# GNN kernel: ordering among the Pool engine's setup instructions, and standalone semaphore increments after several Pool and Vector waits

A Trainium2 kernel in raw Bass, reviewed for correctness before it was run.

## The reference

~~~python
import numpy as np
import jax
import jax.numpy as jnp
def _softmax(x, axis=-1):
    return jax.nn.softmax(x, axis=axis)
def _gelu(x):
    return jax.nn.gelu(x, approximate=True)
def _silu(x):
    return jax.nn.silu(x)
def _sigmoid(x):
    return jax.nn.sigmoid(x)
def _layernorm(x, axis=-1, eps=1e-05):
    m = jnp.mean(x, axis=axis, keepdims=True)
    v = jnp.var(x, axis=axis, keepdims=True)
    return (x - m) / jnp.sqrt(v + eps)
def _scatter_add(tgt, idx, src, axis=0):
    return tgt.at[idx].add(src)
def _segment_sum(src, seg, n):
    return jax.ops.segment_sum(src, seg, n)
kernel_name = 'mk_gnn_preln_d2_gnn_r8_8d78fa'
def setup_inputs(seed: int=0):
    np.random.seed(seed)
    _w = jnp.asarray
    def _rec_inputs():
        import jax
        import jax.numpy as jnp
        _gk = jax.random.key(seed)
        x = -0.0003713 + 1 * jax.random.normal(jax.random.fold_in(_gk, 1), (12500, 128), jnp.float32)
        src = jax.random.randint(jax.random.fold_in(_gk, 2), (200000,), 0, 12500, jnp.int32)
        dst = jnp.minimum((12500 * jax.random.uniform(jax.random.fold_in(_gk, 3), (200000,)) ** 2.0).astype(jnp.int32), 99999)
        _o = jnp.argsort(dst, stable=True)
        src = src[_o]
        dst = dst[_o]
        edge_attr_128 = 5.93493e-05 + 1.00006 * jax.random.normal(jax.random.fold_in(_gk, 12), (200000, 128), jnp.float32)
        edge_attr_64 = -5.16925e-05 + 1.00005 * jax.random.normal(jax.random.fold_in(_gk, 13), (200000, 64), jnp.float32)
        return (x, src, dst, edge_attr_128, edge_attr_64)
    x, src, dst, edge_attr_128, edge_attr_64 = _rec_inputs()
    def _L0_gnn_setup():
        import jax, jax.numpy as jnp
        import numpy as np
        N_NODES = 12500
        N_EDGES = 200000
        IN_DIM = 128
        OUT_DIM = 128
        EDGE_DIM = 64
        key = jax.random.key(seed)
        ks = jax.random.split(key, 8)
        x = jax.random.normal(ks[0], (N_NODES, IN_DIM), dtype=jnp.float32)
        edge_index = jax.random.randint(ks[1], (2, N_EDGES), 0, N_NODES, dtype=jnp.int64)
        edge_attr = jax.random.normal(ks[2], (N_EDGES, EDGE_DIM), dtype=jnp.float32)
        s_self = 1.0 / np.sqrt(IN_DIM)
        s_neigh = 1.0 / np.sqrt(OUT_DIM)
        s_edge = 1.0 / np.sqrt(EDGE_DIM)
        s_fin = 1.0 / np.sqrt(2 * OUT_DIM)
        W_self = jax.random.uniform(ks[3], (OUT_DIM, IN_DIM), jnp.float32, -s_self, s_self)
        W_neigh = jax.random.uniform(ks[4], (OUT_DIM, OUT_DIM), jnp.float32, -s_neigh, s_neigh)
        W_edge = jax.random.uniform(ks[5], (OUT_DIM, EDGE_DIM), jnp.float32, -s_edge, s_edge)
        W_final = jax.random.uniform(ks[6], (OUT_DIM, 2 * OUT_DIM), jnp.float32, -s_fin, s_fin)
        b_final = jax.random.uniform(ks[7], (OUT_DIM,), jnp.float32, -s_fin, s_fin)
        return {'x': x, 'edge_index': edge_index, 'edge_attr': edge_attr, 'W_self': W_self, 'W_neigh': W_neigh, 'W_edge': W_edge, 'W_final': W_final, 'b_final': b_final}
    _L0_gnn_all = _L0_gnn_setup()
    _L0_gnn_in = {k: v for k, v in _L0_gnn_all.items() if k in ('W_self', 'W_neigh', 'W_edge', 'W_final', 'b_final')}
    del _L0_gnn_all
    def _L1_gnn_setup():
        import jax, jax.numpy as jnp
        import numpy as np
        N_NODES = 6250
        N_EDGES = 75000
        HIDDEN = 128
        N_GRAPHS = 32
        key = jax.random.key(seed)
        ks = jax.random.split(key, 8)
        x = jax.random.normal(ks[0], (N_NODES, HIDDEN), dtype=jnp.float32)
        edge_index = jax.random.randint(ks[1], (2, N_EDGES), 0, N_NODES, dtype=jnp.int64)
        edge_attr = jax.random.normal(ks[2], (N_EDGES, HIDDEN), dtype=jnp.float32)
        u = jax.random.normal(ks[3], (N_GRAPHS, HIDDEN), dtype=jnp.float32)
        batch = jax.random.randint(ks[4], (N_NODES,), 0, N_GRAPHS, dtype=jnp.int64)
        s1 = 1.0 / np.sqrt(2 * HIDDEN)
        s2 = 1.0 / np.sqrt(HIDDEN)
        W1 = jax.random.uniform(ks[5], (2 * HIDDEN, HIDDEN), jnp.float32, -s1, s1)
        b1 = jnp.zeros((HIDDEN,), jnp.float32)
        W2 = jax.random.uniform(ks[6], (HIDDEN, HIDDEN), jnp.float32, -s2, s2)
        b2 = jnp.zeros((HIDDEN,), jnp.float32)
        return {'x': x, 'edge_index': edge_index, 'edge_attr': edge_attr, 'u': u, 'batch': batch, 'W1': W1, 'b1': b1, 'W2': W2, 'b2': b2}
    _L1_gnn_all = _L1_gnn_setup()
    _L1_gnn_in = {k: v for k, v in _L1_gnn_all.items() if k in ('u', 'W1', 'b1', 'W2', 'b2')}
    del _L1_gnn_all
    return {'x': x, 'src': src, 'dst': dst, 'edge_attr_128': edge_attr_128, 'edge_attr_64': edge_attr_64, 'L0_gnn_W_self': _L0_gnn_in['W_self'], 'L0_gnn_W_neigh': _L0_gnn_in['W_neigh'], 'L0_gnn_W_edge': _L0_gnn_in['W_edge'], 'L0_gnn_W_final': _L0_gnn_in['W_final'], 'L0_gnn_b_final': _L0_gnn_in['b_final'], 'L1_gnn_u': _L1_gnn_in['u'], 'L1_gnn_W1': _L1_gnn_in['W1'], 'L1_gnn_b1': _L1_gnn_in['b1'], 'L1_gnn_W2': _L1_gnn_in['W2'], 'L1_gnn_b2': _L1_gnn_in['b2']}
def reference(x, src, dst, edge_attr_128, edge_attr_64, L0_gnn_W_self, L0_gnn_W_neigh, L0_gnn_W_edge, L0_gnn_W_final, L0_gnn_b_final, L1_gnn_u, L1_gnn_W1, L1_gnn_b1, L1_gnn_W2, L1_gnn_b2):
    import jax
    import jax.numpy as jnp
    def _L0_gnn_ref(x, edge_index, edge_attr, W_self, W_neigh, W_edge, W_final, b_final):
        import jax, jax.numpy as jnp
        import numpy as np
        N_NODES = 12500
        N_EDGES = 200000
        IN_DIM = 128
        OUT_DIM = 128
        EDGE_DIM = 64
        dst = edge_index[1]
        num_nodes = x.shape[0]
        out_self = x @ W_self.T
        edge_projected = edge_attr @ W_edge.T
        aggregated = jax.ops.segment_sum(edge_projected, dst, num_segments=num_nodes)
        degree = jax.ops.segment_sum(jnp.ones((dst.shape[0],), x.dtype), dst, num_segments=num_nodes)
        degree = jnp.clip(degree, 1.0)
        aggregated = aggregated / degree[:, None]
        out_neigh = aggregated @ W_neigh.T
        h_combined = jnp.concatenate([out_self, out_neigh], axis=1)
        return h_combined @ W_final.T + b_final
    def _L1_gnn_ref(x, edge_index, edge_attr, u, batch, W1, b1, W2, b2):
        import jax, jax.numpy as jnp
        import numpy as np
        N_NODES = 6250
        N_EDGES = 75000
        HIDDEN = 128
        N_GRAPHS = 32
        col = edge_index[1]
        agg = jax.ops.segment_sum(edge_attr, col, num_segments=x.shape[0])
        combined = jnp.concatenate([x, agg], axis=1)
        h = jax.nn.relu(combined @ W1 + b1)
        return h @ W2 + b2
    edge_index = jnp.stack([src, dst])
    batch0 = jnp.zeros((12500,), jnp.int32)
    h = jnp.maximum(_layernorm(x, axis=-1), 0.0)
    x = x + _L0_gnn_ref(h, edge_index, edge_attr_64, L0_gnn_W_self, L0_gnn_W_neigh, L0_gnn_W_edge, L0_gnn_W_final, L0_gnn_b_final)
    h = jnp.maximum(_layernorm(x, axis=-1), 0.0)
    x = x + _L1_gnn_ref(h, edge_index, edge_attr_128, L1_gnn_u, batch0, L1_gnn_W1, L1_gnn_b1, L1_gnn_W2, L1_gnn_b2)
    return x
_drawn_inputs = setup_inputs
def setup_inputs(seed=0):
    import zlib
    import numpy as np
    out = dict(_drawn_inputs(seed))
    spreads = {'L1_gnn_b1': (0.0, 0.1), 'L1_gnn_b2': (0.0, 0.1)}
    factors = {}
    for name, (base, spread) in spreads.items():
        noise = np.random.default_rng([zlib.crc32(name.encode()), seed]).standard_normal(out[name].shape)
        drawn = base * np.exp(spread * noise) if base else spread * noise
        out[name] = jnp.asarray(drawn.astype(out[name].dtype))
    for name, factor in factors.items():
        out[name] = (out[name] * factor).astype(out[name].dtype)
    return out
~~~

## The kernel before

This version failed with a data race:

~~~text
RaceCondition: Serialization hazard (Pool instruction with Q7 core 4 writing SBUF partitions 64-79 then Pool instruction with Q7 core 0 writing SBUF partitions 64-79): the earlier instruction is Pool instruction #11 and engine Pool is only synchronized with Pool instructions through #9 when the current instruction issues; two Q7 cores both reading, or both writing, the same 16 SBUF partitions at the same time can corrupt data and hang the Pool engine (seen on trn2 hardware). Make the Pool engine wait for the earlier instruction's completion before it issues the current one.
Earlier instruction:
I-245 :  PL TensorScalarAffineSelect out=[dt.float32@ident_set:[[128, 128], [1, 128]]] in=[R[Pool_val_1065353216_246], dt.float32@ident_set:[[128, 128], [1, 128]]] base=0 pattern=[[-1, 128]] channel_multiplier=1 compare_op=AluOpType.not_equal fill_value=nan  update:S[s_const]++1
Current instruction:
I-248 :  PL Memset out=[dt.float32@w_c_set+8384:[[129, 1], [1, 1]]] mode=Const constant=1065353216  update:S[s_const]++1
~~~

~~~python
from contextlib import ExitStack
import concourse.bass as bass
from concourse import mybir
F32 = mybir.dt.float32
BF16 = mybir.dt.bfloat16
I32 = mybir.dt.int32
ALU = mybir.AluOpType
ACT = mybir.ActivationFunctionType
AX = mybir.AxisListType
DVE_ONLY = [mybir.EngineType.DVE]
P = 128
EPS = 1e-5
def build_gnn(nc, x, dst, edge_attr_128, edge_attr_64, W_self, W_neigh, W_edge, W_final, b_final,
              W1, b1, W2, b2, out):
    N, D = x.shape
    E = dst.shape[0]
    D64 = edge_attr_64.shape[1]
    WIN = 32
    TPQ = P // WIN
    QE = TPQ * P
    PLW = 96
    TILES = -(-E // P)
    QUADS = -(-E // QE)
    QPC = 2
    SLOTS = 4
    QPI = QPC * SLOTS
    TURNS = E // (QE * QPI)
    TPC = QPC * TPQ
    VQ = (TURNS + 1) * QPI
    VC = VQ // QPC
    LQ = QUADS - TURNS * QPI
    TAIL_E = E - (QUADS - 1) * QE
    assert VQ - QUADS == 1 and LQ % QPC == 1
    TR = -(-TILES // P)
    TABLE = VQ * TPQ
    NT = -(-N // P)
    GN = 4
    GROUPS = -(-NT // GN)
    NPAD = GROUPS * GN * P
    LAST_N = N - (NT - 1) * P
    PAIRS = TURNS + 1
    assert PAIRS * 2 == NT
    GEN_PASSES = -(-N // WIN)
    assert GEN_PASSES * WIN + PLW <= NPAD
    with ExitStack() as ctx:
        def sb(name, shape, dt=F32):
            return ctx.enter_context(nc.sbuf_tensor(name, shape, dt))
        def psum(name, shape):
            return ctx.enter_context(nc.psum_tensor(name, shape, F32))
        def sem(name):
            return ctx.enter_context(nc.semaphore(name))
        agg = sb("agg", [P, 2, NPAD])
        x0 = sb("x0", [P, GROUPS * GN, D])
        ring128 = sb("ring128", [P, SLOTS, TPC, D])
        ring64 = sb("ring64", [P, SLOTS, TPC, D64])
        rel = sb("rel", [P, TABLE])
        rowpos = sb("rowpos", [P, VQ])
        base_f = sb("base_f", [1, VQ])
        base_i = sb("base_i", [1, VQ], I32)
        onehot = sb("onehot", [P, 2, TPC, WIN])
        place = sb("place", [P, 2, QPC, PLW])
        part = sb("part", [P, 2, 200])
        xn = sb("xn", [P, 2, D])
        xb = sb("xb", [P, 2, D])
        hn = sb("hn", [P, 2, D])
        hT = sb("hT", [P, 2, P])
        w_a = sb("w_a", [P, D])
        w_c = sb("w_c", [D64 + 1, D + 1])
        w1a = sb("w1a", [P, D])
        w1b = sb("w1b", [P, D])
        w2 = sb("w2", [P, D])
        b0_bc = sb("b0_bc", [P, D])
        b2_bc = sb("b2_bc", [P, D])
        b1_col = sb("b1_col", [P, 1])
        ident = sb("ident", [P, P])
        ones_f = sb("ones_f", [P, P])
        ones_h = sb("ones_h", [P, 1], BF16)
        iota_win = sb("iota_win", [P, PLW])
        row_in_win = sb("row_in_win", [P, 1])
        eps = sb("eps", [P, 1])
        bn = sb("bn", [P, GN, 6])
        mv = sb("mv", [P, GN, 2])
        std = sb("std", [P, GN])
        rstd = sb("rstd", [P, GN])
        nmr = sb("nmr", [P, GN])
        deg = sb("deg", [P, GN])
        rdeg = sb("rdeg", [P, GN])
        chk = sb("chk", [P, 16])
        viol = sb("viol", [P, 16])
        nviol = sb("nviol", [P, 1])
        gen = sb("gen", [P, 1])
        fast = sb("fast", [P, 1])
        step = sb("step", [P, 1])
        npass = sb("npass", [1, 1], I32)
        flat = x0[:, :, :].rearrange("p t f -> p (t f)")
        TW = TR * P
        dst_i = flat[:, 0:TW].bitcast(I32).rearrange("p (c e) -> p c e", c=TR)
        dst_f = flat[:, TW:2 * TW].rearrange("p (c e) -> p c e", c=TR)
        dst_t = flat[:, 2 * TW:3 * TW]
        first = flat[:, 3 * TW:4 * TW]
        first_off = flat[:, 4 * TW:5 * TW]
        place_off = flat[:, 5 * TW:6 * TW]
        wbase = 6 * TW
        ws_raw = flat[:, wbase:wbase + D]
        wn_raw = flat[:, wbase + D:wbase + 2 * D]
        wf_raw = flat[:, wbase + 2 * D:wbase + 4 * D]
        wfT = flat[:, wbase + 4 * D:wbase + 6 * D].rearrange("p (h o) -> p h o", h=2)
        t1 = flat[:, wbase + 6 * D:wbase + 7 * D]
        we_raw = flat[:, wbase + 7 * D:wbase + 7 * D + D64]
        assert wbase + 8 * D <= NPAD
        r128 = ring128[:, :, :, :].rearrange("p s t f -> p (s t f)")
        GW = GN * P
        stage64 = r128[:, 0:GW]
        h2 = r128[:, GW:2 * GW].rearrange("p (t f) -> p t f", t=GN)
        h2T = r128[:, 2 * GW:3 * GW]
        hid = r128[:, 3 * GW:4 * GW]
        x1b = r128[:, 4 * GW:5 * GW].rearrange("p (t f) -> p t f", t=GN)
        y = r128[:, 5 * GW:7 * GW].rearrange("p (b t f) -> p b t f", b=2, t=GN)
        ps_part = psum("ps_part", [P, 2, 512])
        ps_win = psum("ps_win", [P, 2, 512])
        ps_x = psum("ps_x", [P, 4, 512])
        ps_tp, ps_self, ps_out = ps_x[:, 0, :], ps_x[:, 1, :], ps_x[:, 2, :]
        ps_nb, ps_t2, ps_hid = ps_part, ps_win[:, 0, :], ps_win[:, 1, :]
        s_const = sem("s_const")
        s_dve = sem("s_dve")
        s_dst_clear = sem("s_dst_clear")
        s_dst = sem("s_dst")
        s_w = sem("s_w")
        s_wps = sem("s_wps")
        s_wsb = sem("s_wsb")
        s_dstT = sem("s_dstT")
        s_dst_t = sem("s_dst_t")
        s_bcast = sem("s_bcast")
        s_viol = sem("s_viol")
        s_nviol = sem("s_nviol")
        s_npass = sem("s_npass")
        s_clear = sem("s_clear")
        s_load = [sem(f"s_load{i}") for i in range(SLOTS)]
        s_tailz = sem("s_tailz")
        s_onehot = sem("s_onehot")
        s_mm = sem("s_mm")
        s_evac = sem("s_evac")
        s_placed = sem("s_placed")
        s_added = sem("s_added")
        s_pass = sem("s_pass")
        s_xload = sem("s_xload")
        s_bn = sem("s_bn")
        s_mv = sem("s_mv")
        s_std = sem("s_std")
        s_rstd = sem("s_rstd")
        s_nmr = sem("s_nmr")
        s_h = sem("s_h")
        s_tp = sem("s_tp")
        s_ht = sem("s_ht")
        s_self = sem("s_self")
        s_xb = sem("s_xb")
        s_x0 = sem("s_x0")
        s_stage = sem("s_stage")
        s_nb = sem("s_nb")
        s_deg = sem("s_deg")
        s_x1 = sem("s_x1")
        s_bn2 = sem("s_bn2")
        s_mv2 = sem("s_mv2")
        s_std2 = sem("s_std2")
        s_rstd2 = sem("s_rstd2")
        s_nmr2 = sem("s_nmr2")
        s_h2 = sem("s_h2")
        s_t2 = sem("s_t2")
        s_h2t = sem("s_h2t")
        s_hid = sem("s_hid")
        s_hr = sem("s_hr")
        s_o = sem("s_o")
        s_x1b = sem("s_x1b")
        s_y = sem("s_y")
        s_store = [sem(f"s_store{i}") for i in range(2)]
        C_MM, C_EVAC, C_PLACED, C_ADDED = QPI, 2, 2 * QPC, 2
        XL = 16 * (PAIRS + 1)
        block = ctx.enter_context(nc.Block())
        def passes(eng):
            eng.wait_ge(s_npass, 1)
            return eng.value_load(npass[0:1, 0:1], min_val=1, max_val=GEN_PASSES)
        def passes_total(eng):
            return eng.value_load(npass[0:1, 0:1], min_val=1, max_val=GEN_PASSES) * VQ + C_ADDED
        @block.sync
        def _(sp):
            sp.wait_ge(s_dst_clear, 1)
            full = (TR - 1) * P * P
            rows = (E - full) // P
            sp.dma_start(dst_i[:, 0:TR - 1, :],
                         dst[0:full].rearrange("(c r e) -> r c e", c=TR - 1, r=P)).then_inc(s_dst, 16)
            sp.dma_start(dst_i[0:rows, TR - 1, :],
                         dst[full:full + rows * P].rearrange("(r e) -> r e", e=P)).then_inc(s_dst, 16)
            sp.dma_start(dst_i[rows:rows + 1, TR - 1, 0:E - full - rows * P],
                         dst[full + rows * P:E].rearrange("(r e) -> r e", r=1)).then_inc(s_dst, 16)
            for tile, src in ((ws_raw, W_self), (wn_raw, W_neigh), (wf_raw, W_final), (we_raw, W_edge),
                              (w1a[:], W1[0:D, :]), (w1b[:], W1[D:2 * D, :]), (w2[:], W2),
                              (b0_bc[:], b_final.partition_broadcast(P)), (b2_bc[:], b2.partition_broadcast(P)),
                              (b1_col[:], b1.rearrange("(p o) -> p o", o=1))):
                sp.dma_start(tile, src).then_inc(s_w, 16)
            def load(slot, edge0):
                n = TPC * P
                sp.dma_start(ring128[:, slot, :, :], edge_attr_128[bass.ds(edge0, n), :].rearrange(
                    "(t p) f -> p t f", p=P)).then_inc(s_load[slot], 16)
                sp.dma_start(ring64[:, slot, :, :], edge_attr_64[bass.ds(edge0, n), :].rearrange(
                    "(t p) f -> p t f", p=P)).then_inc(s_load[slot], 16)
            with sp.Fori(0, passes(sp)) as p:
                with sp.Fori(0, TURNS) as it:
                    for c in range(SLOTS):
                        sp.wait_ge(s_mm, p * VQ + it * QPI + (QPC * c + QPC))
                        load(c, it * (QPI * QE) + c * TPC * P)
                        if c == 2:
                            sp.wait_ge(s_x0, p * PAIRS + it + 1)
                            sp.dma_start(xn[:, :, :], x[bass.ds(it * (2 * P), 2 * P), :].rearrange(
                                "(j p) f -> p j f", p=P)).then_inc(s_xload, 16)
                for c in range(SLOTS):
                    if c < SLOTS - 1:
                        sp.wait_ge(s_mm, p * VQ + (TURNS * QPI + QPC * c + QPC))
                        load(c, TURNS * QPI * QE + c * TPC * P)
                    else:
                        sp.wait_ge(s_tailz, p + 1)
                        e0 = (QUADS - 1) * QE
                        whole = TAIL_E // P
                        for ring, src in ((ring128, edge_attr_128), (ring64, edge_attr_64)):
                            sp.dma_start(ring[:, c, 0:whole, :], src[e0:e0 + whole * P, :].rearrange(
                                "(t p) f -> p t f", p=P)).then_inc(s_load[c], 16)
                            sp.dma_start(ring[0:TAIL_E - whole * P, c, whole, :],
                                         src[e0 + whole * P:E, :]).then_inc(s_load[c], 16)
                    if c == 2:
                        sp.wait_ge(s_x0, p * PAIRS + PAIRS)
                        n0 = (NT - 2) * P
                        sp.dma_start(xn[:, 0, :], x[n0:n0 + P, :]).then_inc(s_xload, 16)
                        sp.dma_start(xn[0:LAST_N, 1, :], x[n0 + P:N, :]).then_inc(s_xload, 16)
            with sp.Fori(0, GROUPS // 2) as it:
                for u in range(2):
                    sp.wait_ge(s_y, 2 * it + (u + 2))
                    sp.dma_start(out[bass.ds((2 * it + u) * GW, GW), :].rearrange("(j p) f -> p j f", p=P),
                                 y[:, u, :, :]).then_inc(s_store[u], 16)
            g = GROUPS - 1
            sp.wait_ge(s_y, GROUPS + 1)
            for j in range(GN):
                n0 = (g * GN + j) * P
                if n0 < N:
                    n = min(P, N - n0)
                    sp.dma_start(out[n0:n0 + n, :], y[0:n, 0, j, :]).then_inc(s_store[0], 16)
            sp.wait_ge(s_store[0], 16 * (GROUPS // 2 + NT - g * GN))
            sp.wait_ge(s_store[1], 16 * (GROUPS // 2))
        @block.gpsimd
        def _(pool):
            nc.gpsimd.memset(ident[:], 0.0).then_inc(s_const, 1)
            nc.gpsimd.memset(ones_f[:], 1.0).then_inc(s_const, 1)
            nc.gpsimd.memset(ones_h[:], 1.0).then_inc(s_const, 1)
            nc.gpsimd.memset(eps[:], EPS).then_inc(s_const, 1)
            nc.gpsimd.memset(w_c[:], 0.0).then_inc(s_const, 1)
            pool.wait_ge(s_const, 5)
            nc.gpsimd.affine_select(out=ident[:], in_=ident[:], compare_op=ALU.not_equal, fill=1.0, base=0,
                                    pattern=[[-1, P]], channel_multiplier=1).then_inc(s_const, 1)
            nc.gpsimd.memset(w_c[D64:D64 + 1, D:D + 1], 1.0).then_inc(s_const, 1)
            nc.gpsimd.iota(iota_win[:], pattern=[[1, PLW]], base=0, channel_multiplier=0,
                           allow_small_or_imprecise_dtypes=True).then_inc(s_const, 1)
            for q in range(TPQ):
                nc.gpsimd.iota(row_in_win[q * WIN:(q + 1) * WIN, :], pattern=[[0, 1]], base=0,
                               channel_multiplier=1, allow_small_or_imprecise_dtypes=True).then_inc(s_const, 1)
            nc.gpsimd.memset(agg[:, 1, :], 0.0).then_inc(s_clear, 1)
            def bias_sum(n, landed):
                pool.wait_ge(s_xload, landed)
                pool.wait_ge(s_x0, n + 1)
                nc.gpsimd.tensor_tensor(xb[:, :, :], xn[:, :, :],
                                        b0_bc[:, :].unsqueeze(1).to_broadcast([P, 2, D]), ALU.add).then_inc(s_xb, 1)
            pool.wait_ge(s_w, 160)
            with pool.Fori(0, passes(pool)) as p:
                with pool.Fori(0, TURNS) as it:
                    bias_sum(p * PAIRS + it, p * XL + it * 16 + 16)
                pool.wait_ge(s_mm, p * VQ + VQ)
                whole = TAIL_E // P
                nc.gpsimd.memset(ring128[:, SLOTS - 1, whole:TPQ, :], 0.0)
                nc.gpsimd.memset(ring64[:, SLOTS - 1, whole:TPQ, :], 0.0).then_inc(s_tailz, 1)
                bias_sum(p * PAIRS + (PAIRS - 1), p * XL + XL)
            def stage(g):
                pool.wait_ge(s_nb, g + 1)
                nc.gpsimd.tensor_copy(stage64[0:D64 + 1, :], agg[0:D64 + 1, 1, bass.ds(g * GW, GW)]).then_inc(s_stage, 1)
            def add_b2(g):
                pool.wait_ge(s_x1, g + 2)
                pool.wait_ge(s_y, g + 1)
                nc.gpsimd.tensor_tensor(x1b, x0[:, bass.ds(g * GN, GN), :],
                                        b2_bc[:, :].unsqueeze(1).to_broadcast([P, GN, D]), ALU.add).then_inc(s_x1b, 1)
            pool.wait_ge(s_added, passes_total(pool))
            stage(0)
            with pool.Fori(0, GROUPS - 1) as g:
                stage(g + 1)
                add_b2(g)
            add_b2(GROUPS - 1)
        @block.tensor
        def _(pe):
            pe.wait_ge(s_const, 12)
            pe.wait_ge(s_dve, 1)
            for c in range(TR):
                last = nc.tensor.transpose(ps_x[:, c // 4, (c % 4) * P:(c % 4 + 1) * P], dst_f[:, c, :], ident[:])
            last.then_inc(s_dstT, 1)
            pe.wait_ge(s_w, 160)
            for h in range(2):
                last = nc.tensor.transpose(ps_part[:, 0, h * P:(h + 1) * P], wf_raw[:, h * P:(h + 1) * P], ident[:])
            last.then_inc(s_wps, 1)
            pe.wait_ge(s_wsb, 1)
            nc.tensor.matmul(ps_part[:, 1, 0:D], ws_raw, wfT[:, 0, :], start=True, stop=True)
            nc.tensor.matmul(ps_part[:, 1, D:2 * D], wn_raw, wfT[:, 1, :], start=True, stop=True).then_inc(s_wps, 1)
            pe.wait_ge(s_wsb, 2)
            nc.tensor.matmul(ps_part[0:D64, 0, 0:D], we_raw, t1, start=True, stop=True).then_inc(s_wps, 1)
            pe.wait_ge(s_dst_t, 1)
            for b in range(4):
                w = TW // 4
                last = nc.tensor.matmul(ps_x[:, b, 0:w], ones_f[0:1, :], dst_t[0:1, b * w:(b + 1) * w],
                                        start=True, stop=True)
            last.then_inc(s_bcast, 1)
            pe.wait_ge(s_viol, 1)
            nc.tensor.matmul(ps_x[:, 3, 0:1], ones_f[:], nviol[:], start=True, stop=True).then_inc(s_nviol, 1)
            pe.wait_ge(s_clear, 3)
            pe.wait_ge(s_wsb, 3)
            pe.sem_inc(s_mm, C_MM)
            pe.sem_inc(s_placed, C_PLACED)
            def window_sums(slot, q, k, chunk, landed):
                if q == 0:
                    pe.wait_ge(s_load[slot], landed)
                    pe.wait_ge(s_onehot, chunk + 1)
                buf = q % 2
                pe.wait_ge(s_evac, k + 1)
                oh = onehot[:, slot % 2, :, :]
                for t in range(TPQ):
                    rows = slice(t * WIN, (t + 1) * WIN)
                    nc.tensor.matmul(ps_part[rows, buf, 0:D], oh[:, q * TPQ + t, :],
                                     ring128[:, slot, q * TPQ + t, :], start=True, stop=True, tile_position=(0, t * WIN))
                for t in range(TPQ):
                    rows = slice(t * WIN, (t + 1) * WIN)
                    nc.tensor.matmul(ps_part[rows, buf, D:D + D64], oh[:, q * TPQ + t, :],
                                     ring64[:, slot, q * TPQ + t, :], start=True, stop=True, tile_position=(0, t * WIN))
                halves = oh[:, q * TPQ:(q + 1) * TPQ, :].rearrange("p t n -> p (t n)").bitcast(BF16)
                nc.tensor.matmul(ps_part[:, buf, D + D64:D + D64 + 1],
                                 halves.rearrange("p (n h) -> p n h", h=2)[:, :, 1], ones_h[:],
                                 start=True, stop=True).then_inc(s_mm, 1)
            def place_sums(slot, q, k):
                buf = q % 2
                pe.wait_ge(s_evac, k + (1 + C_EVAC))
                pe.wait_ge(s_added, k + 1)
                rhs = place[:, slot % 2, q, :]
                nc.tensor.matmul(ps_win[:, buf, 0:PLW], part[:, buf, 0:D], rhs, start=True, stop=True)
                nc.tensor.matmul(ps_win[0:D64 + 1, buf, PLW:2 * PLW], part[:, buf, D:D + D64 + 1], rhs,
                                 start=True, stop=True).then_inc(s_placed, 1)
            def self_part(step_, n):
                if step_ == 0:
                    pe.wait_ge(s_h, n + 1)
                    for j in range(2):
                        last = nc.tensor.transpose(ps_tp[:, j * P:(j + 1) * P], hn[:, j, :], ident[:])
                    last.then_inc(s_tp, 1)
                else:
                    pe.wait_ge(s_ht, n + 1)
                    pe.wait_ge(s_x0, n + 1)
                    for j in range(2):
                        last = nc.tensor.matmul(ps_self[:, j * D:(j + 1) * D], hT[:, j, :], w_a[:], start=True, stop=True)
                    last.then_inc(s_self, 1)
            def edge_turn(p, it, quads, last):
                k0 = p * VQ + it * QPI
                for i in range(quads):
                    slot, q = i // QPC, i % QPC
                    uses = p * (TURNS + 1) + it
                    landed = uses * 32 + 32
                    if slot == SLOTS - 1:
                        landed = landed + p * 32 + (32 if last else 0)
                    window_sums(slot, q, k0 + i, p * VC + it * SLOTS + slot, landed)
                    if i:
                        place_sums((i - 1) // QPC, (i - 1) % QPC, k0 + i - 1)
                    if i == 3:
                        self_part(0, p * PAIRS + it)
                    if i == 5:
                        self_part(1, p * PAIRS + it)
                place_sums((quads - 1) // QPC, (quads - 1) % QPC, k0 + quads - 1)
            with pe.Fori(0, passes(pe)) as p:
                with pe.Fori(0, TURNS) as it:
                    edge_turn(p, it, QPI, False)
                edge_turn(p, TURNS, LQ, True)
                pe.wait_ge(s_added, p * VQ + (QUADS + C_ADDED))
                pe.sem_inc(s_mm, 1)
                pe.sem_inc(s_placed, 1)
            pe.sem_inc(s_nb, 1)
            pe.sem_inc(s_o, 1)
            pe.wait_ge(s_added, passes_total(pe))
            def neigh(g):
                pe.wait_ge(s_stage, g + 1)
                pe.wait_ge(s_x1, g + 1)
                for j in range(GN):
                    o = (j % 2) * (D + 1)
                    last = nc.tensor.matmul(ps_nb[:, j // 2, o:o + D + 1], stage64[0:D64 + 1, j * P:(j + 1) * P], w_c[:],
                                            start=True, stop=True)
                last.then_inc(s_nb, 1)
            def layer1(g, more):
                pe.wait_ge(s_h2, g + 1)
                pe.wait_ge(s_h2t, g + 1)
                for j in range(GN):
                    last = nc.tensor.transpose(ps_t2[:, j * P:(j + 1) * P], h2[:, j, :], ident[:])
                last.then_inc(s_t2, 1)
                if more:
                    neigh(g + 1)
                pe.wait_ge(s_hr, g + 1)
                nc.tensor.matmul(ps_hid, w1b[:], agg[:, 0, bass.ds(g * GW, GW)], start=True, stop=False)
                pe.wait_ge(s_h2t, g + 2)
                nc.tensor.matmul(ps_hid, w1a[:], h2T, start=False, stop=True).then_inc(s_hid, 1)
                pe.wait_ge(s_hr, g + 2)
                pe.wait_ge(s_y, g + 1)
                for j in range(GN):
                    last = nc.tensor.matmul(ps_out[:, j * D:(j + 1) * D], hid[:, j * P:(j + 1) * P], w2[:],
                                            start=True, stop=True)
                last.then_inc(s_o, 1)
            neigh(0)
            with pe.Fori(0, GROUPS - 1) as g:
                layer1(g, True)
            layer1(GROUPS - 1, False)
        @block.scalar
        def _(act):
            act.sem_inc(s_evac, C_EVAC)
            act.wait_ge(s_wps, 1)
            nc.scalar.copy(wfT, ps_part[:, 0, 0:2 * P].rearrange("p (h o) -> p h o", h=2)).then_inc(s_wsb, 1)
            act.wait_ge(s_wps, 2)
            nc.scalar.copy(w_a[:], ps_part[:, 1, 0:D])
            nc.scalar.copy(t1, ps_part[:, 1, D:2 * D]).then_inc(s_wsb, 1)
            act.wait_ge(s_wps, 3)
            act.wait_ge(s_const, 12)
            nc.scalar.copy(w_c[0:D64, 0:D], ps_part[0:D64, 0, 0:D]).then_inc(s_wsb, 1)
            def evacuate(q, k):
                buf = q % 2
                act.wait_ge(s_mm, k + (1 + C_MM))
                act.wait_ge(s_placed, k + (C_PLACED - 1))
                nc.scalar.copy(part[:, buf, 0:D + D64 + 1], ps_part[:, buf, 0:D + D64 + 1]).then_inc(s_evac, 1)
            def ln1(step_, n):
                if step_ == 0:
                    act.wait_ge(s_mv, n + 1)
                    nc.scalar.activation(std[:, 0:2], mv[:, 0:2, 1], ACT.Sqrt, bias=eps[:], scale=1.0).then_inc(s_std, 1)
                elif step_ == 1:
                    act.wait_ge(s_nmr, n + 1)
                    for j in range(2):
                        last = nc.scalar.activation(hn[:, j, :], xn[:, j, :], ACT.Relu, bias=nmr[:, j:j + 1],
                                                    scale=rstd[:, j:j + 1])
                    last.then_inc(s_h, 1)
                else:
                    act.wait_ge(s_tp, n + 1)
                    nc.scalar.copy(hT[:, :, :].rearrange("p j n -> p (j n)"), ps_tp[:, 0:2 * P]).then_inc(s_ht, 1)
            def edge_turn(p, it, quads):
                k0 = p * VQ + it * QPI
                n = p * PAIRS + it
                for i in range(quads):
                    evacuate(i % QPC, k0 + i)
                    if i in (0, 1, 4):
                        ln1((0, 1, 4).index(i), n)
            act.wait_ge(s_const, 12)
            with act.Fori(0, passes(act)) as p:
                with act.Fori(0, TURNS) as it:
                    edge_turn(p, it, QPI)
                edge_turn(p, TURNS, LQ)
                act.wait_ge(s_added, p * VQ + (QUADS + C_ADDED))
                act.sem_inc(s_evac, 1)
            act.sem_inc(s_h2t, 1)
            act.sem_inc(s_hr, 1)
            def norm2(g):
                act.wait_ge(s_mv2, g + 1)
                nc.scalar.activation(std[:, :], mv[:, :, 1], ACT.Sqrt, bias=eps[:], scale=1.0).then_inc(s_std2, 1)
                act.wait_ge(s_nmr2, g + 1)
                act.wait_ge(s_t2, g)
                for j in range(GN):
                    last = nc.scalar.activation(h2[:, j, :], x0[:, bass.ds(g * GN + j, 1), :].rearrange("p o f -> p (o f)"),
                                                ACT.Relu, bias=nmr[:, j:j + 1], scale=rstd[:, j:j + 1])
                last.then_inc(s_h2, 1)
            def turn2(g):
                act.wait_ge(s_t2, g + 1)
                act.wait_ge(s_hid, g)
                nc.scalar.copy(h2T, ps_t2).then_inc(s_h2t, 1)
            def hidden(g):
                act.wait_ge(s_hid, g + 1)
                act.wait_ge(s_o, g + 1)
                nc.scalar.activation(hid, ps_hid, ACT.Relu, bias=b1_col[:], scale=1.0).then_inc(s_hr, 1)
            norm2(0)
            with act.Fori(0, GROUPS - 1) as g:
                turn2(g)
                hidden(g)
                norm2(g + 1)
            turn2(GROUPS - 1)
            hidden(GROUPS - 1)
        @block.vector
        def _(dve):
            own = [0]
            def link(ins):
                own[0] += 1
                ins.then_inc(s_dve, 1)
                dve.wait_ge(s_dve, own[0])
            nc.vector.memset(dst_i[:, TR - 1, :], -1).then_inc(s_dst_clear, 1)
            dve.sem_inc(s_added, C_ADDED)
            dve.sem_inc(s_x0, 1)
            dve.sem_inc(s_x1, 1)
            dve.sem_inc(s_y, 1)
            nc.vector.memset(chk[:], 0.0)
            nc.vector.memset(ps_win[:, :, 0:2 * PLW], 0.0).then_inc(s_clear, 1)
            dve.wait_ge(s_dst, 48)
            link(nc.vector.tensor_copy(dst_f, dst_i))
            nc.vector.memset(agg[:, 0, :], 0.0).then_inc(s_clear, 1)
            nc.vector.memset(rel[:, :], -1.0)
            dve.wait_ge(s_dstT, 1)
            for b in range(4):
                w = min(4 * P, TW - b * 4 * P)
                last = nc.vector.tensor_copy(dst_t[:, b * 4 * P:b * 4 * P + w], ps_x[:, b, 0:w])
            last.then_inc(s_dst_t, 1)
            dve.wait_ge(s_bcast, 1)
            for b in range(4):
                w = TW // 4
                last = nc.vector.tensor_copy(first[:, b * w:(b + 1) * w], ps_x[:, b, 0:w])
            link(last)
            TB = QUADS * TPQ
            f4 = first[:, 0:TB].rearrange("p (k q) -> p k q", q=TPQ)
            nc.vector.tensor_tensor(first_off[:, 0:TB].rearrange("p (k q) -> p k q", q=TPQ), f4,
                                    f4[:, :, 0:1].to_broadcast([P, QUADS, TPQ]), ALU.subtract)
            link(nc.vector.tensor_tensor(rel[:, 0:TB], dst_t[:, 0:TB], first[:, 0:TB], ALU.subtract))
            link(nc.vector.tensor_tensor(place_off[:, 0:TB], rel[:, 0:TB], first_off[:, 0:TB], ALU.add))
            whole, half = E // P, E % P
            tests = ((rel[:, 0:whole], ALU.max, WIN, rel[0:half, whole:TILES]),
                     (place_off[:, 0:whole], ALU.max, PLW, place_off[0:half, whole:TILES]),
                     (dst_t[:, 0:whole], ALU.max, N, dst_t[0:half, whole:TILES]),
                     (rel[:, 0:whole], ALU.min, 0, rel[0:half, whole:TILES]),
                     (first_off[:, 0:TILES], ALU.min, 0, None),
                     (first[:, 0:TILES], ALU.min, 0, None))
            for i, (a, op, _, rest) in enumerate(tests):
                last = nc.vector.tensor_reduce(chk[:, 2 * i:2 * i + 1], a, AX.X, op)
                if rest is not None:
                    last = nc.vector.tensor_copy(chk[0:half, 2 * i + 1:2 * i + 2], rest)
            link(last)
            for i, (_, op, bound, _) in enumerate(tests):
                last = nc.vector.tensor_scalar(viol[:, 2 * i:2 * i + 2], chk[:, 2 * i:2 * i + 2], float(bound), None,
                                               ALU.is_ge if op == ALU.max else ALU.is_lt)
            link(last)
            nc.vector.tensor_reduce(nviol[:], viol[:, 0:2 * len(tests)], AX.X, ALU.add).then_inc(s_viol, 1)
            dve.wait_ge(s_nviol, 1)
            link(nc.vector.tensor_scalar(gen[:], ps_x[:, 3, 0:1], 0.5, None, ALU.is_ge))
            nc.vector.tensor_scalar(npass[0:1, :], gen[0:1, :], float(GEN_PASSES - 1), 1.0, ALU.mult, ALU.add).then_inc(s_npass, 1)
            nc.vector.tensor_scalar(fast[:], gen[:], -1.0, 1.0, ALU.mult, ALU.add)
            link(nc.vector.tensor_scalar(step[:], gen[:], float(WIN), None, ALU.mult))
            link(nc.vector.scalar_tensor_tensor(rel[:, 0:TB], first[:, 0:TB], gen[:, 0:1], rel[:, 0:TB], ALU.mult, ALU.add))
            link(nc.vector.tensor_scalar(rel[:, 0:TB], rel[:, 0:TB], step[:, 0:1], None, ALU.add))
            dve.wait_ge(s_const, 12)
            nc.vector.memset(rowpos[:, QUADS:VQ], -1.0)
            nc.vector.memset(base_f[:, QUADS:VQ], 0.0)
            offs = first_off[:, 0:TB].rearrange("p (k q) -> p k q", q=TPQ)
            for q in range(TPQ):
                r = slice(q * WIN, (q + 1) * WIN)
                nc.vector.tensor_scalar(rowpos[r, 0:QUADS], offs[r, :, q], fast[r, 0:1], row_in_win[r, 0:1], ALU.mult, ALU.add)
            link(nc.vector.tensor_scalar(base_f[0:1, 0:QUADS], f4[0:1, :, 0], fast[0:1, 0:1], step[0:1, 0:1],
                                         ALU.mult, ALU.subtract))
            def one_hots(slot, tile0, quad0, chunk):
                dve.wait_ge(s_placed, chunk * QPC + QPC)
                b = slot % 2
                nc.vector.tensor_tensor(onehot[:, b, :, :], iota_win[:, 0:WIN].unsqueeze(1).to_broadcast([P, TPC, WIN]),
                                        rel[:, bass.ds(tile0, TPC)].unsqueeze(2).to_broadcast([P, TPC, WIN]), ALU.is_equal)
                nc.vector.tensor_tensor(place[:, b, :, :], iota_win[:, :].unsqueeze(1).to_broadcast([P, QPC, PLW]),
                                        rowpos[:, bass.ds(quad0, QPC)].unsqueeze(2).to_broadcast([P, QPC, PLW]),
                                        ALU.is_equal).then_inc(s_onehot, 1)
            def add_sums(q, k, base):
                dve.wait_ge(s_placed, k + (1 + C_PLACED))
                dve.wait_ge(s_added, k + C_ADDED)
                sums = agg[:, :, bass.ds(base, PLW)]
                nc.vector.tensor_tensor(sums, ps_win[:, q % 2, 0:2 * PLW].rearrange("p (a n) -> p a n", a=2), sums,
                                        ALU.add).then_inc(s_added, 1)
            def ln1(step_, n, landed, pair):
                if step_ == 0:
                    dve.wait_ge(s_xload, landed)
                    for j in range(2):
                        last = nc.vector.bn_stats(bn[:, j, :], xn[:, j, :])
                    last.then_inc(s_bn, 1)
                    dve.wait_ge(s_bn, n + 1)
                    for j in range(2):
                        last = nc.vector.bn_aggr(mv[:, j, :], bn[:, j, :])
                    last.then_inc(s_mv, 1)
                elif step_ == 1:
                    dve.wait_ge(s_std, n + 1)
                    nc.vector.reciprocal(rstd[:, 0:2], std[:, 0:2]).then_inc(s_rstd, 1)
                    dve.wait_ge(s_rstd, n + 1)
                    nc.vector.scalar_tensor_tensor(nmr[:, 0:2], mv[:, 0:2, 0], -1.0, rstd[:, 0:2], ALU.mult,
                                                   ALU.mult).then_inc(s_nmr, 1)
                else:
                    dve.wait_ge(s_self, n + 1)
                    dve.wait_ge(s_xb, n + 1)
                    nc.vector.tensor_tensor(x0[:, bass.ds(pair * 2, 2), :],
                                            ps_self[:, 0:2 * D].rearrange("p (j f) -> p j f", j=2), xb[:, :, :],
                                            ALU.add).then_inc(s_x0, 1)
            def edge_turn(p, it, quads, landed):
                k0 = p * VQ + it * QPI
                c0 = p * VC + it * SLOTS
                n = p * PAIRS + it
                one_hots(0, it * (QPI * TPQ), it * QPI, c0)
                one_hots(1, it * (QPI * TPQ) + TPC, it * QPI + QPC, c0 + 1)
                _, bases = nc.values_load_multi_w_load_instructions(
                    base_i[0:1, bass.ds(it * QPI, QPI)], engines=DVE_ONLY, min_val=0, max_val=NPAD - PLW)
                ln1(0, n, landed, it)
                for i in range(quads):
                    add_sums(i % QPC, k0 + i, bases[i])
                    if i % QPC == QPC - 1 and i // QPC + 2 < SLOTS:
                        s = i // QPC + 2
                        one_hots(s, it * (QPI * TPQ) + s * TPC, it * QPI + s * QPC, c0 + s)
                    if i in (0, 6):
                        ln1(1 if i == 0 else 2, n, landed, it)
            with dve.Fori(0, passes(dve)) as p:
                nc.vector.tensor_scalar(base_f[:, :], base_f[:, :], step[0:1, 0:1], None, ALU.add)
                nc.vector.tensor_scalar(rel[:, 0:TB], rel[:, 0:TB], step[:, 0:1], None, ALU.subtract).then_inc(s_pass, 1)
                dve.wait_ge(s_pass, 3 * p + 1)
                nc.vector.tensor_copy(base_i[:, :], base_f[:, :]).then_inc(s_pass, 1)
                dve.wait_ge(s_pass, 3 * p + 2)
                with dve.Fori(0, TURNS) as it:
                    edge_turn(p, it, QPI, p * XL + it * 16 + 16)
                edge_turn(p, TURNS, LQ, p * XL + XL)
                dve.wait_ge(s_added, p * VQ + (QUADS + C_ADDED))
                dve.sem_inc(s_added, 1)
                dve.sem_inc(s_pass, 1)
            nc.vector.memset(x0[:, NT:GROUPS * GN, :], 0.0).then_inc(s_deg, 1)
            dve.wait_ge(s_deg, 1)
            def x_after_layer0(g):
                dve.wait_ge(s_nb, g + 2)
                nb = ps_nb[:, :, 0:2 * (D + 1)].rearrange("p b (t c) -> p b t c", t=2)
                nc.vector.tensor_scalar(deg[:, :].rearrange("p (b t) -> p b t", b=2), nb[:, :, :, D], 1.0, None,
                                        ALU.max).then_inc(s_deg, 1)
                dve.wait_ge(s_deg, 2 * g + 2)
                nc.vector.reciprocal(rdeg[:, :], deg[:, :]).then_inc(s_deg, 1)
                dve.wait_ge(s_deg, 2 * g + 3)
                for j in range(GN):
                    row = x0[:, bass.ds(g * GN + j, 1), :].rearrange("p o f -> p (o f)")
                    last = nc.vector.scalar_tensor_tensor(row, nb[:, j // 2, j % 2, 0:D], rdeg[:, j:j + 1], row,
                                                          ALU.mult, ALU.add)
                last.then_inc(s_x1, 1)
                dve.wait_ge(s_x1, g + 2)
                for j in range(GN):
                    last = nc.vector.bn_stats(bn[:, j, :], x0[:, bass.ds(g * GN + j, 1), :].rearrange("p o f -> p (o f)"))
                last.then_inc(s_bn2, 1)
                dve.wait_ge(s_bn2, g + 1)
                for j in range(GN):
                    last = nc.vector.bn_aggr(mv[:, j, :], bn[:, j, :])
                last.then_inc(s_mv2, 1)
                dve.wait_ge(s_std2, g + 1)
                nc.vector.reciprocal(rstd[:, :], std[:, :]).then_inc(s_rstd2, 1)
                dve.wait_ge(s_rstd2, g + 1)
                dve.wait_ge(s_h2, g)
                nc.vector.scalar_tensor_tensor(nmr[:, :], mv[:, :, 0], -1.0, rstd[:, :], ALU.mult,
                                               ALU.mult).then_inc(s_nmr2, 1)
            def result(g, u, stored):
                dve.wait_ge(s_o, g + 2)
                dve.wait_ge(s_x1b, g + 1)
                dve.wait_ge(s_store[u], stored)
                nc.vector.tensor_tensor(y[:, u, :, :], ps_out.rearrange("p (t f) -> p t f", t=GN), x1b, ALU.add).then_inc(s_y, 1)
            x_after_layer0(0)
            with dve.Fori(0, GROUPS // 2) as it:
                for u in range(2):
                    x_after_layer0(2 * it + (u + 1))
                    result(2 * it + u, u, 16 * it)
            result(GROUPS - 1, 0, 16 * (GROUPS // 2))
_USED = ['x', 'dst', 'edge_attr_128', 'edge_attr_64', 'L0_gnn_W_self', 'L0_gnn_W_neigh', 'L0_gnn_W_edge',
         'L0_gnn_W_final', 'L0_gnn_b_final', 'L1_gnn_W1', 'L1_gnn_b1', 'L1_gnn_W2', 'L1_gnn_b2']
def kernel(**inputs):
    import numpy as _np
    import concourse.bacc as _bacc
    from concourse import mybir as _mybir
    from concourse.bass_utils import run_bass_kernel_spmd as _run
    nc = _bacc.Bacc("TRN2", target_bir_lowering=False, num_devices=1)
    arrays, args = {}, []
    for name in _USED:
        a = _np.ascontiguousarray(inputs[name])
        arrays[f"in_{name}_dram"] = a
        args.append(nc.dram_tensor(f"in_{name}_dram", a.shape, _mybir.dt.from_np(a.dtype), kind="ExternalInput").ap())
    args.append(nc.dram_tensor("out_0_dram", inputs['x'].shape, _mybir.dt.float32, kind="ExternalOutput").ap())
    build_gnn(nc, *args)
    r = _run(nc, [arrays], core_ids=[0])
    return r.results[0]["out_0_dram"]
~~~

## The change

The change orders the Pool engine's setup work, so that an instruction starting at partition 32, 64 or 96 does not overlap another Pool instruction that touches the same partitions through different Q7 cores. Each step waits on `s_const` for the previous one, up to the clear of `agg[:, 1, :]`. A helper `apart` adds a standalone increment of a new semaphore, `s_waits_passed`, after some Pool and Vector waits, which separates those waits from the instructions behind them. Arithmetic and layout stay as they were.

~~~diff
--- before.py
+++ after.py
@@ -121,8 +121,9 @@
         ps_x = psum("ps_x", [P, 4, 512])
         ps_tp, ps_self, ps_out = ps_x[:, 0, :], ps_x[:, 1, :], ps_x[:, 2, :]
         ps_nb, ps_t2, ps_hid = ps_part, ps_win[:, 0, :], ps_win[:, 1, :]
         s_const = sem("s_const")
+        s_waits_passed = sem("s_waits_passed")
         s_dve = sem("s_dve")
         s_dst_clear = sem("s_dst_clear")
         s_dst = sem("s_dst")
         s_w = sem("s_w")
@@ -180,8 +181,10 @@
             eng.wait_ge(s_npass, 1)
             return eng.value_load(npass[0:1, 0:1], min_val=1, max_val=GEN_PASSES)
         def passes_total(eng):
             return eng.value_load(npass[0:1, 0:1], min_val=1, max_val=GEN_PASSES) * VQ + C_ADDED
+        def apart(eng):
+            eng.sem_inc(s_waits_passed, 1)
         @block.sync
         def _(sp):
             sp.wait_ge(s_dst_clear, 1)
             full = (TR - 1) * P * P
@@ -253,14 +256,18 @@
             nc.gpsimd.memset(w_c[:], 0.0).then_inc(s_const, 1)
             pool.wait_ge(s_const, 5)
             nc.gpsimd.affine_select(out=ident[:], in_=ident[:], compare_op=ALU.not_equal, fill=1.0, base=0,
                                     pattern=[[-1, P]], channel_multiplier=1).then_inc(s_const, 1)
+            pool.wait_ge(s_const, 6)
             nc.gpsimd.memset(w_c[D64:D64 + 1, D:D + 1], 1.0).then_inc(s_const, 1)
+            pool.wait_ge(s_const, 7)
             nc.gpsimd.iota(iota_win[:], pattern=[[1, PLW]], base=0, channel_multiplier=0,
                            allow_small_or_imprecise_dtypes=True).then_inc(s_const, 1)
             for q in range(TPQ):
+                pool.wait_ge(s_const, 8 + q)
                 nc.gpsimd.iota(row_in_win[q * WIN:(q + 1) * WIN, :], pattern=[[0, 1]], base=0,
                                channel_multiplier=1, allow_small_or_imprecise_dtypes=True).then_inc(s_const, 1)
+            pool.wait_ge(s_const, 12)
             nc.gpsimd.memset(agg[:, 1, :], 0.0).then_inc(s_clear, 1)
             def bias_sum(n, landed):
                 pool.wait_ge(s_xload, landed)
                 pool.wait_ge(s_x0, n + 1)
@@ -270,14 +277,16 @@
             with pool.Fori(0, passes(pool)) as p:
                 with pool.Fori(0, TURNS) as it:
                     bias_sum(p * PAIRS + it, p * XL + it * 16 + 16)
                 pool.wait_ge(s_mm, p * VQ + VQ)
+                apart(pool)
                 whole = TAIL_E // P
                 nc.gpsimd.memset(ring128[:, SLOTS - 1, whole:TPQ, :], 0.0)
                 nc.gpsimd.memset(ring64[:, SLOTS - 1, whole:TPQ, :], 0.0).then_inc(s_tailz, 1)
                 bias_sum(p * PAIRS + (PAIRS - 1), p * XL + XL)
             def stage(g):
                 pool.wait_ge(s_nb, g + 1)
+                apart(pool)
                 nc.gpsimd.tensor_copy(stage64[0:D64 + 1, :], agg[0:D64 + 1, 1, bass.ds(g * GW, GW)]).then_inc(s_stage, 1)
             def add_b2(g):
                 pool.wait_ge(s_x1, g + 2)
                 pool.wait_ge(s_y, g + 1)
@@ -568,8 +577,9 @@
                     for j in range(2):
                         last = nc.vector.bn_stats(bn[:, j, :], xn[:, j, :])
                     last.then_inc(s_bn, 1)
                     dve.wait_ge(s_bn, n + 1)
+                    apart(dve)
                     for j in range(2):
                         last = nc.vector.bn_aggr(mv[:, j, :], bn[:, j, :])
                     last.then_inc(s_mv, 1)
                 elif step_ == 1:
@@ -605,8 +615,9 @@
                 nc.vector.tensor_scalar(rel[:, 0:TB], rel[:, 0:TB], step[:, 0:1], None, ALU.subtract).then_inc(s_pass, 1)
                 dve.wait_ge(s_pass, 3 * p + 1)
                 nc.vector.tensor_copy(base_i[:, :], base_f[:, :]).then_inc(s_pass, 1)
                 dve.wait_ge(s_pass, 3 * p + 2)
+                apart(dve)
                 with dve.Fori(0, TURNS) as it:
                     edge_turn(p, it, QPI, p * XL + it * 16 + 16)
                 edge_turn(p, TURNS, LQ, p * XL + XL)
                 dve.wait_ge(s_added, p * VQ + (QUADS + C_ADDED))
@@ -627,12 +638,14 @@
                     last = nc.vector.scalar_tensor_tensor(row, nb[:, j // 2, j % 2, 0:D], rdeg[:, j:j + 1], row,
                                                           ALU.mult, ALU.add)
                 last.then_inc(s_x1, 1)
                 dve.wait_ge(s_x1, g + 2)
+                apart(dve)
                 for j in range(GN):
                     last = nc.vector.bn_stats(bn[:, j, :], x0[:, bass.ds(g * GN + j, 1), :].rearrange("p o f -> p (o f)"))
                 last.then_inc(s_bn2, 1)
                 dve.wait_ge(s_bn2, g + 1)
+                apart(dve)
                 for j in range(GN):
                     last = nc.vector.bn_aggr(mv[:, j, :], bn[:, j, :])
                 last.then_inc(s_mv2, 1)
                 dve.wait_ge(s_std2, g + 1)
~~~

## The check

The check is the build for the chip, then a run in the instruction-level simulator with its race detector on. The run must end, and the outputs must be finite and agree with the reference within bounds. The ways it can end:

A. it passes
B. a data race: two accesses to the same memory (SBUF, PSUM or DRAM) that nothing orders, a PSUM bank conflict among them
C. a semaphore race: a wait that different increments can meet, or an increment or clear that is not ordered with a wait and can change what the wait sees
D. deadlock or hang: instructions wait on each other for ever, whether the build finds the cycle, the simulator stops, or the run times out
E. NaN or inf turns up in an output or on the way
F. wrong values: finite, but they differ from the reference by more than the check allows
G. a read of memory that was never written or still holds another tile's data, or an access out of bounds
H. the build refuses the kernel: no space, an operand or instruction that the hardware rules do not allow, or a check of the builder such as low-precision accumulation
I. the chip stops the program with an error

## The review, before the run

**Pool setup, the reported hazard.** Five memsets bring `s_const` to 5 and `affine_select` makes it 6.
- The `w_c[D64:D64 + 1, D:D + 1]` memset waits for 6 and makes 7. `iota_win` waits for 7 and makes 8.
- The four `row_in_win` iotas wait for 8, 9, 10 and 11 and end at 12. `agg[:, 1, :]` waits for 12.
- Every wait equals the increments issued before it, and only Pool increments `s_const`. No wait can be met early or starve. PE, ACT and DVE still wait for 12.

The tool message shows that an access starting at partition 64 runs on core 0. The shifted accesses are therefore `w_c[64:65]` and `row_in_win` at 32, 64 and 96. Each is now fenced before and after. Every later Pool instruction (`bias_sum`, the tail memsets, `stage`, `add_b2`) starts at partition 0, so core k keeps partitions 16k to 16k+15. No second hazard of this kind is left.

**`s_waits_passed`.** Pool and DVE both increment it and nothing waits on it. With one pass it receives 1 + 25 from Pool and 49 + 1 + 50 from DVE. It can neither block nor release anything. It deserves the least trust, because two unordered engines share it and its purpose is not visible. Here only `sem_inc` on the two engines raises it and nothing waits on it, so a race has nothing to act on.

**Path taken.** `dst` is sorted and has at least about 8 edges per node. A tile spans about 16 nodes against 32, and a quad about 64 against 96. So `gen` = 0 and `npass` = 1.

**Edge loop.** TURNS = 48, VQ = 392, QUADS = 391, LQ = 7.
- `ring128`/`ring64`: the load waits `s_mm >= it*8+2c+2`. With the initial 8 this means the previous use is finished. `s_load` waits cover both DMAs (four for the last slot 3).
- Tail: Pool waits `s_mm >= 392`, which is 384 window sums. It clears tiles 2 and 3, and SP waits on `s_tailz` before loading 320 edges.
- `ps_part`, `part`, `ps_win`: the waits `k + 1`, `k + (C_PLACED - 1)` and `s_added >= k + 1` all mean quad k-2 has left that buffer. PE and its reader stay in different banks.
- `onehot`/`place`: `chunk*QPC+QPC` with the initial 4 means chunk-2 has been placed.
- `xn`: the reload waits on `s_x0`, behind Pool's `s_xb` and, through PE, ACT's read. XL = 800 = 48·16 + 32.
- `base_i`: the register loads follow the wait for `3 * p + 2`.

**Circular waits.** In one turn, DVE `ln1(0)` precedes `add_sums(0)`, and ACT's three LN steps need only earlier DVE or PE work. PE's `self_part` at 3 and 5 feeds DVE at 6. The last turn has i = 0..6, so all steps occur.

**Second phase.** `s_added` ends at 2 + 391 + 1 = 394 = `passes_total`.
- The last `x0` write follows `add_sums(6)`, so 393 does not cover it. The later memset with `s_deg` and its wait do.
- `s_deg` waits of 2g+2 and 2g+3 match one increment plus two per group.
- `stage64`, `h2T`, `hid`, `x1b` and `y` each wait for their previous reader. `s_store[0]` ends at 16·14.
- The reused ring memory is dead, because PE waited for every load.

**Same-engine reads.** The Trainium skill's VectorE page says the pipeline drain does not make a read after write safe. `bn`, `mv`, `rstd`, `deg`, `agg` and the `x0` rows each have their own wait or a transitive one through ACT or PE. Setup uses `link`.

**Uninitialised data.** Partitions 65 to 127 of the second `ps_win` half come from the DVE memset; the 65-row matmul leaves them alone. `rowpos[:, 391]`, `rel` past 1564, the missing rows of `dst_i` and `x0[:, 98:100]` are all written. Table column 1563 gives `rel` 0, but `rowpos` is far negative and its data is zero.

**Numerics and space.** fp32 data throughout; the bf16 view only counts exact ones. The variance of the zero rows is guarded by `eps`. SBUF use is about 204 kB per partition, and the previous version built.

What remains is an untested later part, since the earlier run stopped in Pool's setup.

A 64%, B 13%, C 8%, D 4%, E 1%, F 3%, G 3%, H 3%, I 1%.

Forecast: A

## The result

The version passed the check.

## Why

The printed run decides the first point. The version before stopped on `affine_select` over `ident` (Q7 core 4, partitions 64-79) followed by the memset of `w_c[D64:D64 + 1, D:D + 1]` (Q7 core 0, the same partitions), with nothing making Pool wait between them. The changed version passed.

**Pool setup.** `pool.wait_ge(s_const, 6)` now stands between those two instructions. The count closes:
- five memsets reach 5 and `affine_select` makes 6;
- the `w_c` memset makes 7 and `iota_win` makes 8;
- the four `row_in_win` iotas make 9 to 12, behind `8 + q`, which is 8, 9, 10 and 11.

Only Pool increments `s_const`, so each wait names exactly the instructions in front of it.

The message puts an access starting at partition 64 on core 0. By that reading, two slips would have kept a hazard:
- Without `pool.wait_ge(s_const, 7)`, `iota_win` would let core 4 write partitions 64-79 while core 0 still wrote row 64 of `w_c`.
- Without `pool.wait_ge(s_const, 12)`, the `agg[:, 1, :]` memset would meet the last iota on partitions 96 to 127.

A wait one too high, such as 8 before `iota_win`, would hang, since nothing else raises the semaphore. None of these slips was run.

**Later Pool work.** `bias_sum`, the tail memsets, `stage` and `add_b2` all start at partition 0, so core k stays on its own 16 partitions. The tail memsets wait for `s_mm >= p * VQ + VQ`. In the first pass that is 392, or 8 initial plus 384 window sums, so both quads of the last slot have been read. One increment of `s_tailz` serves both memsets: each core takes them in order, so the second completes on all cores only after the first.

**PSUM.** `pe.wait_ge(s_evac, k + 1)` with two initial increments means evacuations 0 to k-2 are done. Evacuation k-1 may still run, but in the other bank of `ps_part`. The single-buffered banks are ordered too:
- `ps_tp`: PE waits for `s_ht` in `self_part(1)` before any later transpose.
- `ps_self`: PE waits for `s_x0 >= n + 1`, with one initial increment.
- `ps_out`: PE waits for `s_y >= g + 1`, also with one initial increment.
- `ps_nb`, `ps_t2` and `ps_hid`: PE waits for `s_x1`, `s_h2t` and `s_hr` to reach `g + 1`, each with one initial increment.

Dropping one of the initial increments would stall the first trip; adding one could admit a writer too early.

**Second phase.** `s_added` ends at 2 + 391 + 1 = 394, which is `passes_total` for one pass. The last `x0` addition comes after the last `add_sums`, so it is covered by the later memset with `s_deg` and `dve.wait_ge(s_deg, 1)`.

**Not settled.** The waits and the `apart` calls arrived together. No run leaves the calls out, so it is unknown whether they were needed, or why those waits had to be separated from the instructions behind them. By the code, `s_waits_passed` has no waiter, so no wait depends on its value.

Waits 9 to 11 are not proved necessary either. By the same mapping, consecutive `row_in_win` iotas use cores 0 and 1 on different partitions. The pass also shows one set of inputs. That `gen` is 0 and one pass is taken follows from the density of `dst`, not from a printed value.

## On a chip

The simulator run leaves real timing and libnrt's execution untested, and nothing shown is a chip run of this kernel. The Trainium skill's GPSIMD page reports, measured on trn2, that consecutive Pool instructions do not hold the Q7 cores together. The new waits address that in Pool's setup, but whether the detector models every such overlap is not shown.

## The review in hindsight

The forecast was right. The deciding step was to list every increment of `s_const` against every new wait, then to ask which Pool instructions start away from partition 0. That covered the hazard in the message and the two neighbours it did not name, `iota_win` and the `agg` memset.

Two gaps are real. "No second hazard of this kind is left" rests on a core mapping inferred from one line of one message, and the review did not say how thin that was. The line "PE and its reader stay in different banks" was worked out for `ps_part` and `ps_win` only. `ps_tp`, `ps_self` and `ps_out` are single-buffered and needed their own line: PE waits on `s_ht`, `s_x0` and `s_y`. So did `ps_nb`, `ps_t2` and `ps_hid`, where PE waits on `s_x1`, `s_h2t` and `s_hr`.

The doubt over `s_waits_passed` was handled properly: no waiter, so no wait depends on its value, with the purpose left open.

## What to carry to other kernels

When a Pool instruction starts at a partition other than 0, check the Pool instructions on both sides that no wait separates from it: the detector's message shows that such an access can put a different Q7 core on partitions an earlier instruction is still writing, and program order does not separate the two. Fence before and after it with the producer's completion semaphore, and, where that engine alone raises the semaphore, count the increments so that each wait equals the number issued so far. Where a fix adds something whose purpose is unclear, find who waits on it. A semaphore that nobody waits on orders nothing by its value.
